# A change to a kernel

A Trainium2 kernel in raw Bass. Each change is traced through the code before it is run; then its result is given, and at the end why.

## The inputs

From the reference program:

~~~python
kernel_name = 'mk_recurrent_d1_jaxref_r4_8a5df0'
~~~

The reference program's inputs, by name, type and shape:

~~~text
L0_attn_hidden_states: float32 [8, 512, 512]
L0_attn_Wqkv_w: float32 [4096, 512]
L0_attn_Wqkv_b: float32 [4096]
L0_attn_lambda_q1: float32 [128]
L0_attn_lambda_k1: float32 [128]
L0_attn_lambda_q2: float32 [128]
L0_attn_lambda_k2: float32 [128]
L0_attn_subln_w: float32 [256]
L0_attn_out_w: float32 [512, 2048]
L0_attn_out_b: float32 [512]
L0_ffn_weight: float32 [512, 512]
L0_ffn_bias: float32 [512]
~~~

## The kernel

This version passes the check below. Parts that the changes do not touch are left out, as marked.

~~~python
import math
from collections import namedtuple
from contextlib import ExitStack
import concourse.bass as bass
from concourse import mybir
F32 = mybir.dt.float32
F16 = mybir.dt.float16
BF16 = mybir.dt.bfloat16
I32 = mybir.dt.int32
ALU = mybir.AluOpType
ACT = mybir.ActivationFunctionType
AX = mybir.AxisListType
MAX_REDUCE = bass.bass_isa.ReduceOp.max
P = 128
B, S, HID = 8, 512, 512
NT = S // P
NC = HID // P
G = 4
CH = 4096
D = 128
E = 2 * D
QC, KC, VC = 0, 16, 24
OC = 16
STEPS = 8
NS = G * STEPS
LAYER = 1
LAMBDA_INIT = 0.8 - 0.6 * math.exp(-0.3 * LAYER)
EPS = 1e-5
HID_ROOT = math.sqrt(HID) * 1.001
EXP_MASK = 0x7F800000
X_SCALE = 16.0
ON_SCALE = 2.0 ** 11
SQ_SCALE = 2.0 ** -4 / ON_SCALE
MASKED = -2.0 ** 126
BIG = 2.0 ** 127
AHEAD = 2
PH = 4 - AHEAD
ROUND = (22 << 23) + (1 << 22)
QUANT = 6
QLINKS = 5
QUANT_AT = {(s + ds, slot): [(k + a, op) for a, op in ops] for s, k in ((1, 0), (3, 2)) for ds, slot, ops in (
    (0, "maxima", [(0, 0), (0, 1), (0, 2), (0, 3)]),
    (0, "projected", [(0, 4), (0, 5), (1, 0), (1, 1), (1, 2), (1, 3)]),
    (1, "projected", [(1, 4), (1, 5)]))}
NORM_AT = {7: range(NT)}
X_STEP = 5
FFN_STEP = 20
W_STEP = STEPS
PROJ_AT = range(STEPS)
PROJ = [("k", 0), ("k", 1), ("q", 0), ("q", 1), ("q", 2), ("q", 3), ("v", 0), ("v", 1)]
LAST_PIECES = [[(0, 1), (1, 2), (2, 3), (3, 4), (4, 6), (6, 9), (9, 12), (12, 16)], [(0, 16)]]
LAST_STEP = 3 * STEPS - 2
def schedule(has_prev, has_next):
    steps = [[] for _ in range(NS)]
    for g in (1, 2, 3):
        at = PROJ_AT if g < 3 else (0, 0, 1, 1, 2, 3, 3, 4)
        for s, (kind, j) in zip(at, PROJ):
            steps[(g - 1) * STEPS + s].append((kind, g, j))
    for k in range(NT):
        if has_prev:
            steps[2 * k + 1].append(("out", 0, k))
        first = FFN_STEP + k if has_next else LAST_STEP + 2 * k
        steps[first + 1].append(("ffn", 0, k))
    if has_next:
        last = 3 * STEPS
        for s, (kind, j) in zip(PROJ_AT, PROJ):
            steps[last + s].append((kind, 0, j))
    else:
        pieces = [(k, p) for k in range(NT - 2) for p in range(len(LAST_PIECES[k]))]
        for s, (k, p) in enumerate(pieces):
            steps[LAST_STEP + s].insert(0, ("last", p, k))
    return steps
PROLOGUE = [(kind, 0, j) for kind, j in PROJ]
X_SPLIT = {16: 0, 18: 1, 21: 2, 22: 3}
X_TURN = {21: (0, 1), 22: (2,), 23: (3,)}
Fill = namedtuple("Fill", "kind g j n hi v ffn gate out bank prev")
def plan():
    n = hi = v = ffn = 0
    used, held, bank = [-1, -1], None, 1
    rows = []
    for b in range(-1, B):
        steps = schedule(b > 0, b < B - 1) if b >= 0 else [PROLOGUE]
        for step in steps:
            row = []
            for kind, g, j in step:
                gate = 4 * b + j
                out = 4 * b + (j if kind == "last" else j - NT)
                bank = held if kind == "last" and g else 1 - (bank if held is None else held)
                row.append(Fill(kind, g, j, n, hi, v, ffn, gate, out, bank, used[bank]))
                if kind == "last":
                    held = bank if LAST_PIECES[j][g][1] < OC else None
                used[bank] = n
                n += 1
                hi += kind in ("q", "k")
                v += kind == "v"
                ffn += kind == "ffn"
            rows.append(row)
    end = []
    for k in (NT - 2, NT - 1):
        bank = 1 - bank
        end.append(Fill("out", 0, k, n, 0, 0, 0, 0, (B - 1) * NT + k, bank, used[bank]))
        used[bank] = n
        n += 1
    return rows[0], rows[1:], end
FIRST, PLAN, END = plan()
LAST_FFN = [-1] + [f.n for row in PLAN for f in row if f.kind == "ffn"]
assert len(FIRST) % 2 == 0
NSTEPS = B * NS
def place(n):
    return n // NS, n % NS // STEPS, n % STEPS, (n % STEPS // 2 + 1) * P
def fill_of(kind, b, g, j):
    rows = [FIRST, *PLAN]
    lo = max(0, b * NS + 1 - (NS // 4 if g == 0 and kind in ("q", "k", "v") else 0))
    for row in rows[lo:lo + NS + NS // 4]:
        for f in row:
            if (f.kind, f.g, f.j) == (kind, g, j):
                return f.n
    raise KeyError((kind, b, g, j))
WB = 2 * NC * G
OB = OC * HID // 512
SETUP_BANKS = 4
def setup_order():
    order = [("w", n) for n in range(8)]
    i = 0
    for n in range(8, WB):
        order.append(("w", n))
        if n % 3 == 2 and n >= 14:
            order.append(("fill", i))
            i += 1
    return order + [("fill", m) for m in range(i, len(PROLOGUE))] + [("scores", 0)] + [("o", n) for n in range(OB)] \
        + [("ahead", 0)]
def build(nc, x_d, wqkv_d, bqkv_d, lq1_d, lk1_d, lq2_d, lk2_d, sub_d, ow_d, ob_d, fw_d, fb_d, out_d):
# ... lines 133 to 135 left out
    with ctx:
        def sb(name, shape, dt):
            return ctx.enter_context(nc.sbuf_tensor(name, shape, dt))
        def sem(name):
            return ctx.enter_context(nc.semaphore(name))
        wqkv = sb("wqkv", [P, 2, NC, CH], F16)
        wout = sb("wout", [P, 2, OC, HID], F16)
        wffn = sb("wffn", [P, NC, HID], BF16)
        xT = sb("xT", [P, 2, NC, S], F16)
        heads = sb("heads", [P, 8192], F32)
        qkv = sb("qkv", [P, 8192], F32)
        oT = heads[:].bitcast(F16).rearrange("p (c s t) -> p c s t", s=2, c=OC)
        qkv16 = qkv[:].bitcast(F16).rearrange("p (u n) -> p u n", u=2)
        qT = [qkv16[:, u, 0:4096].rearrange("p (s c t) -> p s c t", s=2, c=4) for u in range(2)]
        kT = [qkv16[:, u, 4096:6144].rearrange("p (s c t) -> p s c t", s=2, c=2) for u in range(2)]
        vv = [qkv16[:, u, 6144:8192].rearrange("p (s k e) -> p s k e", s=2, k=NT) for u in range(2)]
        xin = sb("xin", [P, NT, HID], F32)
        aq = sb("aq", [P, NT, HID], BF16)
        aqT = sb("aqT", [P, NC, P], BF16)
        gate = sb("gate", [P, NT, HID], F32)
        pp = sb("pp", [P, S], F32)
        ph = sb("ph", [P, PH, 2 * S], F16)
        pT = sb("pT", [P, AHEAD, 2 * NT, P], F16)
        on = sb("on", [P, 2, 2, 2, P], F16)
        junk = sb("junk", [P, E], BF16)
        v32 = sb("v32", [P, 2, E], F32)
        res = sb("res", [P, HID], F32)
        xres = sb("xres", [P, HID], F32)
        ident = sb("ident", [P, P], F32)
        mask = sb("mask", [P, S], BF16)
        vbias = sb("vbias", [P, G, E], F32)
        obias = sb("obias", [P, HID], F32)
        fbias = sb("fbias", [P, HID], F32)
        bnat = v32[0:34, 0, 0:P]
        lam4, lam2 = pp, v32[:, 1, :]
        t2 = v32[:].rearrange("p a e -> p (a e)")
        xh = [t[:].bitcast(F16).rearrange("p (s h) -> p s h", s=2) for t in (res, xres)]
        spare = pT[:, 1, :, :].rearrange("p c t -> p (c t)").bitcast(F32)
        bT = spare[:, 0:34]
        babs, bgrp, bound = [spare[:, 64 + 32 * t:96 + 32 * t].rearrange("p (g c) -> p g c", g=G) for t in range(3)]
        amax = sb("amax", [P, G, 8], F32)
        scl = sb("scl", [P, G, 8], F32)
        bsc = sb("bsc", [P, G, 8], F32)
        ssc = sb("ssc", [P, 16], F32)
        small = sb("small", [P, 64], F32)
        neglam, sigma, cout = small[:, 0:1], small[:, 1:2], small[:, 2:3]
        eg = small[:, 4:8]
        subs = small[:, 8:10]
        minushalf = small[:, 10:11]
        eps = small[:, 11:12]
# ... lines 186 to 204 left out
        ps = ctx.enter_context(nc.psum_tensor("ps", [P, 8, 512], F32))
# ... lines 206 to 216 left out
        res_free = sem("res_free")
# ... lines 218 to 245 left out
        oT_done = [sem(f"oT_done{h}") for h in range(2)]
        fill_done = sem("fill_done")
        fill_hi = sem("fill_hi")
        fill_free = sem("fill_free")
# ... lines 250 to 252 left out
        tanh_one = sem("tanh_one")
        gate_done = sem("gate_done")
        gated = sem("gated")
        summed = sem("summed")
        stat1 = sem("stat1")
        stat2 = sem("stat2")
        veps = sem("veps")
        rstd_done = sem("rstd_done")
        centred = sem("centred")
        xn_done = sem("xn_done")
        xh_hi = sem("xh_hi")
        xh_lo = sem("xh_lo")
        xT_done = [sem(f"xT_done{u}") for u in range(2)]
        aT_done = sem("aT_done")
        wT_done = sem("wT_done")
        q_link = sem("q_link")
        step_done = sem("step_done")
        q_added = sem("q_added")
        round_done = sem("round_done")
        q_done = sem("q_done")
        block = ctx.enter_context(nc.Block())
        def wait(eng, s, value):
            if isinstance(value, int) and value <= 0:
                return
            eng.wait_ge(s, value)
        def slot(kind, n):
            t = n if kind == "w" else n + 4
            base = qkv if t < 8 else heads
            return base[:, (t % 8) * 1024:(t % 8 + 1) * 1024].rearrange("p (a n) -> p a n", a=2)
        def setup_bank(m):
            return ps[:, 4 + m % SETUP_BANKS, :]
        def tile_chunk(n):
            g, kind = n // 4, n % 4
            return [KC + 2 * g, QC + 4 * g, QC + 4 * g + 2, VC + 2 * g][kind]
        def chunk_of(kind, g, j):
            return {"q": QC + 4 * g, "k": KC + 2 * g, "v": VC + 2 * g}[kind] + j
        def scol(kind, g, j):
            return {"k": 0, "q": 2, "v": 6}[kind] + (j if kind != "v" else 0)
        def dst(kind, g, j, part):
            return (qT if kind == "q" else kT)[g % 2][:, part, j, :]
        @block.sync
        def _(sp):
            sp.dma_start(bnat[0:32, :], bqkv_d.rearrange("(c p) -> c p", p=P)).then_inc(ld_small, 16)
            sp.dma_start(bnat[32:34, :], sub_d.rearrange("(c p) -> c p", p=P)).then_inc(ld_small, 16)
            def load_w(n):
                c = tile_chunk(n)
                sp.dma_start(slot("w", n), wqkv_d[c * P:(c + 2) * P, :].rearrange("(a p) h -> p a h", p=P))\
                  .then_inc(ld_w[n], 16)
            sp.dma_start(xin[:], x_v[0]).then_inc(ld_x, 16)
            for n, v in enumerate((lq1_d, lk1_d, lq2_d, lk2_d)):
                sp.dma_start(lam4[:, n * D:(n + 1) * D], v.partition_broadcast(P)).then_inc(ld_lam, 16)
            for n in range(4):
                load_w(n)
            sp.dma_start(vbias[:].rearrange("p g e -> p (g e)"),
                         bqkv_d[VC * P:CH].partition_broadcast(P)).then_inc(ld_bias, 16)
            sp.dma_start(obias[:], ob_d.partition_broadcast(P)).then_inc(ld_bias, 16)
            sp.dma_start(fbias[:], fb_d.partition_broadcast(P)).then_inc(ld_bias, 16)
            def transpose_x(n):
                k = n % NT
                sp.wait_ge(xh_lo, n + 1)
                sp.dma_start_transpose(xT[:, :, :, k * P:(k + 1) * P].rearrange("p s a t -> p (s a) t"),
                                       xh[n % 2].rearrange("p s h -> p (s h)")).then_inc(xT_done[n % 2], 16)
            for k in range(NT):
                transpose_x(k)
            for n in range(4, 16):
                load_w(n)
            sp.dma_start(gate[:], fw_d.rearrange("(k p) h -> p k h", p=P)).then_inc(ld_fw, 16)
            for n in range(8):
                sp.wait_ge(su_sq, n // 4 + 2)
                sp.wait_ge(su_pe, 2 * (n + 5))
                nb, half = n // 2, n % 2
                sp.dma_start(slot("o", n), ow_d[nb * P:(nb + 1) * P, half * 1024:(half + 1) * 1024]
                             .rearrange("p (a n) -> p a n", a=2)).then_inc(ld_ow[n], 16)
            def transpose_p(n):
                w = place(n)[3]
                wait(sp, ph_lo, n + 1)
                wait(sp, pv_done, n - AHEAD + 1)
                sp.dma_start_transpose(pT[:, n % AHEAD, 0:2 * w // P, :], ph[:, n % PH, 0:2 * w])\
                  .then_inc(pT_done[n % AHEAD], 16)
            def transpose_o(n):
                b, g, r, _ = place(n)
                i, h = r // 2, r % 2
                wait(sp, on_lo, n + 1)
                if b and g == 0:
                    sp.wait_ge(fill_done, fill_of("out", b, 0, i) + 1)
                c = 4 * g + 2 * h
                sp.dma_start_transpose(oT[:, c:c + 2, :, i * P:(i + 1) * P].rearrange("p c s t -> p (c s) t"),
                                       on[:, h].rearrange("p c s t -> p (c s t)")).then_inc(oT_done[h], 16)
            def residual(b, k):
                sp.dma_start(xres[:], x_v[b, :, k, :]).then_inc(ld_res, 16)
            def store(b, k):
                sp.wait_ge(summed, b * NT + k + 1)
                sp.dma_start(out_v[b, :, k, :], res[:]).then_inc(res_free, 16)
            for n in range(AHEAD - 1):
                transpose_p(n)
            for n in range(NSTEPS):
                b, s = n // NS, n % NS
                if n + AHEAD - 1 < NSTEPS:
                    transpose_p(n + AHEAD - 1)
                if n == NSTEPS - 1:
                    store(b, 0)
                    residual(b, 1)
                if n:
                    transpose_o(n - 1)
                if s == X_STEP and b + 1 < B:
                    sp.wait_ge(q_done, b * NT + 2 * NT if b else NT)
                    sp.dma_start(xin[:], x_v[b + 1]).then_inc(ld_x, 16)
                if b == 0 and W_STEP < s <= W_STEP + NT:
                    k = s - W_STEP - 1
                    sp.wait_ge(q_done, NT + k + 1)
                    sp.dma_start_transpose(wffn[:, :, k * P:(k + 1) * P], gate[:, k, :].bitcast(BF16)[:, 0:HID])\
                      .then_inc(wT_done, 16)
                for k in X_TURN.get(s, ()) if b + 1 < B else ():
                    if k == 0:
                        sp.wait_ge(fill_done, fill_of("v", b, G - 1, 1) + 1)
                    transpose_x((b + 1) * NT + k)
                for f in PLAN[n + 1] if n + 1 < NSTEPS else ():
                    if f.kind == "ffn":
                        sp.wait_ge(q_done, b * NT + (NT if b else 0) + f.j + 1)
                        wait(sp, fill_done, LAST_FFN[f.gate] + 1)
                        sp.dma_start_transpose(aqT[:], aq[:, f.j, :]).then_inc(aT_done, 16)
                if s == 0 and b:
                    for u in range(2):
                        sp.wait_ge(xT_done[u], 16 * (b + 1) * NT // 2)
                    residual(b - 1, 0)
                if b and s in (3, 5, 7, 9):
                    store(b - 1, (s - 3) // 2)
                    if s < 9:
                        residual(b - 1, (s - 1) // 2)
                if b == B - 1 and s == LAST_STEP:
                    residual(b, 0)
            transpose_o(NSTEPS - 1)
            for k in range(1, NT):
                if k > 1:
                    residual(B - 1, k)
                store(B - 1, k)
            sp.wait_ge(res_free, 16 + 16 * B * NT)
        @block.tensor
        def _(pe):
            mm, tr = nc.tensor.matmul, nc.tensor.transpose
            def split3(out, pairs, start=True, stop=True):
                n = len(pairs)
                for j, ((ah, al), (bh, bl)) in enumerate(pairs):
                    mm(out, ah, bh, start=start and j == 0, stop=False)
                    mm(out, ah, bl, start=False, stop=False)
                    last = mm(out, al, bh, start=False, stop=stop and j == n - 1)
                return last
            def fill(f):
                kind, g, j = f.kind, f.g, f.j
                wait(pe, fill_free, f.prev + 1)
                bank = fbank[f.bank]
                if kind in ("q", "k"):
                    c = chunk_of(kind, g, j)
                    ch = slice(c * P, (c + 1) * P)
                    last = split3(bank, [((wqkv[:, 0, a, ch], wqkv[:, 1, a, ch]), (xT[:, 0, a, :], xT[:, 1, a, :]))
                                         for a in range(NC)])
                elif kind == "v":
                    c = chunk_of(kind, g, 0)
                    ch = slice(c * P, (c + 2) * P)
                    for half in range(2):
                        tok = slice((2 * j + half) * P, (2 * j + half + 1) * P)
                        last = split3(bank[:, half * E:(half + 1) * E],
                                      [((xT[:, 0, a, tok], xT[:, 1, a, tok]), (wqkv[:, 0, a, ch], wqkv[:, 1, a, ch]))
                                       for a in range(NC)])
                elif kind == "ffn":
                    for a in range(NC):
                        last = mm(bank, aqT[:, a, :], wffn[:, a, :], start=a == 0, stop=a == NC - 1)
                else:
                    tok = slice(j * P, (j + 1) * P)
                    pairs = [((oT[:, c, 0, tok], oT[:, c, 1, tok]), (wout[:, 0, c, :], wout[:, 1, c, :]))
                             for c in range(OC)]
                    first, end = LAST_PIECES[j][g] if kind == "last" else (0, OC)
                    heads_in = f.out // NT * (G * NT) + j + 1
                    if first < OC - 4:
                        for h in range(2):
                            pe.wait_ge(oT_done[h], 16 * (heads_in + (G - 2) * NT))
                        last = split3(bank, pairs[first:min(end, OC - 4)], start=first == 0, stop=False)
                    if end == OC:
                        for h in range(2):
                            pe.wait_ge(oT_done[h], 16 * (heads_in + (G - 1) * NT))
                        last = split3(bank, pairs[OC - 4:], start=False)
                last.then_inc(fill_done, 1)
            def scores(n):
                b, g, r, w = place(n)
                i, h = r // 2, r % 2
                if r < 2 and n >= 2:
                    pe.wait_ge(fill_free, fill_of("q", b, g, 2 * h + 1) + 1)
                wait(pe, ph_lo, n - 1)
                for m in range(2):
                    q, k = qT[g % 2], kT[g % 2]
                    tok = slice(i * P, w)
                    out = sc_ps[n % 2][:, m, 0:w]
                    qh, ql = q[:, 0, 2 * h + m, tok], q[:, 1, 2 * h + m, tok]
                    mm(out, qh, k[:, 0, m, 0:w], start=True, stop=False)
                    mm(out, qh, k[:, 1, m, 0:w], start=False, stop=False)
                    last = mm(out, ql, k[:, 0, m, 0:w], start=False, stop=True)
                last.then_inc(scores_done, 1)
            def attend(n):
                b, g, r, w = place(n)
                i, u, t = r // 2, n % 2, n % AHEAD
                if r in (0, 4):
                    pe.wait_ge(v_lo, 8 * b + 2 * g + (1 if r == 0 else 2))
                pe.wait_ge(pT_done[t], 16 * (n // AHEAD + 1))
                wait(pe, on_lo, n - 1)
                v = vv[g % 2]
                split3(o_ps[u], [((pT[:, t, k, :], pT[:, t, i + 1 + k, :]), (v[:, 0, k, :], v[:, 1, k, :]))
                                 for k in range(i + 1)]).then_inc(pv_done, 1)
            pe.wait_ge(consts, 10)
            pe.wait_ge(ld_small, 32)
            tr(ps[:, 7, 0:34], bnat, ident[0:34, 0:34]).then_inc(su_bT, 1)
            pe.wait_ge(su_link, 1)
            for kind, n in setup_order():
                if kind == "fill":
                    if n == 0:
                        for u in range(2):
                            pe.wait_ge(xT_done[u], 16 * NT // 2)
                        pe.wait_ge(su_free, 8)
                    fill(FIRST[n])
                    continue
                if kind == "scores":
                    pe.wait_ge(fill_free, len(PROLOGUE) - 4)
                    scores(0)
                    continue
                if kind == "ahead":
                    pe.wait_ge(su_free, WB + OB)
                    pe.wait_ge(fill_free, len(PROLOGUE) - 2)
                    for a in range(1, AHEAD):
                        scores(a)
                    continue
                m = n + (WB if kind == "o" else 0)
                pe.wait_ge((ld_w if kind == "w" else ld_ow)[n // 2], 16)
                wait(pe, su_free, m - (SETUP_BANKS - 1))
                for c in range(4):
                    last = tr(setup_bank(m)[:, c * P:(c + 1) * P], slot(kind, n // 2)[:, n % 2, c * P:(c + 1) * P], ident[:])
                last.then_inc(su_pe, 1)
            for n in range(NSTEPS):
                b, s = n // NS, n % NS
                if n + AHEAD < NSTEPS:
                    scores(n + AHEAD)
                for f in PLAN[n]:
                    if f.kind == "k" and f.g == 0 and f.j == 0:
                        for u in range(2):
                            pe.wait_ge(xT_done[u], 16 * (b + 2) * NT // 2)
                    elif f.kind == "ffn":
                        pe.wait_ge(wT_done, 16 * NT)
                        pe.wait_ge(aT_done, 16 * (f.gate + 1))
                    fill(f)
                attend(n)
            for f in END:
                fill(f)
        @block.scalar
        def _(act):
            run = nc.scalar.activation
            act.wait_ge(su_req, 1)
            run(lamv[:, 2:4], lamv[:, 0:2], ACT.Exp).then_inc(su_exp, 1)
            def square(n):
                t, a = n // 2, n % 2
                act.wait_ge(ld_w[t], 16)
                c, col = tile_chunk(t) + a, 2 * (t % 4) + a
                ins = run(wqkv[:, 0, :, c * P:(c + 1) * P], slot("w", t)[:, a, :].rearrange("p (a n) -> p a n", a=NC),
                          ACT.Square, accum_out=amax[:, t // 4, col:col + 1])
                if n % 8 == 7:
                    ins.then_inc(su_sq, 1)
            def w_high(n):
                t, a = n // 2, n % 2
                act.wait_ge(su_scale, t // 4 + 1)
                act.wait_ge(su_pe, n + 1)
                c, col = tile_chunk(t) + a, 2 * (t % 4) + a
                run(wqkv[:, 0, :, c * P:(c + 1) * P], setup_bank(n).rearrange("p (a n) -> p a n", a=NC),
                    ACT.Copy, scale=scl[:, t // 4, col:col + 1]).then_inc(su_hi, 1)
            def o_square(t):
                act.wait_ge(ld_ow[t], 16)
                nb, c0 = t // 2, t % 2 * 8
                ins = run(wout[:, 0, c0:c0 + 8, nb * P:(nb + 1) * P],
                          slot("o", t).rearrange("p a (c n) -> p (a c) n", n=P), ACT.Square,
                          accum_out=oamax[:, t:t + 1])
                if t == 7:
                    ins.then_inc(su_sq, 1)
            def o_high(n):
                act.wait_ge(su_scale, G + 1)
                act.wait_ge(su_pe, WB + n + 1)
                nb, c0 = n // 4, n % 4 * 4
                v = setup_bank(WB + n).rearrange("p (c e n) -> p e c n", c=2, e=2)
                w = wout[:, 0, c0:c0 + 4, nb * P:(nb + 1) * P].rearrange("p (c e) n -> p e c n", e=2)
                for e in range(2):
                    last = run(w[:, e], v[:, e], ACT.Copy, scale=subs[:, e:e + 1])
                last.then_inc(su_hi, 1)
            def fill(f):
                kind, g, j, n = f.kind, f.g, f.j, f.n
                bank = fbank[f.bank]
                if kind in ("q", "k"):
                    act.wait_ge(fill_done, n + 1)
                    run(dst(kind, g, j, 0), bank, ACT.Identity, bias=bsc[:, g, scol(kind, g, j):scol(kind, g, j) + 1])\
                        .then_inc(fill_hi, 1)
                elif kind == "v":
                    act.wait_ge(fill_free, n + 1)
                    run(vv[g % 2][:, 0, 2 * j:2 * j + 2, :], v32[:], ACT.Copy).then_inc(v_hi, 1)
                elif kind == "ffn":
                    act.wait_ge(fill_free, n + 1)
                    wait(act, gate_done, f.gate)
                    wait(act, v_lo, f.v)
                    run(t2, gate[:, j, :], ACT.Tanh, scale=0.5).then_inc(tanh_done, 1)
            def exps(n):
                u, w = n % 2, place(n)[3]
                wait(act, eps_done, n - 5)
                for a, m in enumerate((1, 0)):
                    act.wait_ge(max_done, 2 * n + a + 1)
                    sc = sc_ps[u][:, m, 0:w]
                    if m == 0:
                        wait(act, comb_done, n)
                    run(sc if m else pp[:, 0:w], sc, ACT.Exp, bias=ebias[:, u, m:m + 1], scale=-1.0,
                        accum_out=psum_l[:, n % 6, m:m + 1]).then_inc(exp_done, 1)
            def p_hi(n):
                u, w = n % 2, place(n)[3]
                act.wait_ge(comb_done, n + 1)
                if n >= PH:
                    act.wait_ge(pT_done[(n - PH) % AHEAD], 16 * ((n - PH) // AHEAD + 1))
                run(ph[:, n % PH, 0:w], sc_ps[u][:, 1, 0:w], ACT.Copy, scale=sigma).then_inc(ph_hi, 1)
            def square_o(n):
                act.wait_ge(pv_done, n + 1)
                run(junk[:], o_ps[n % 2], ACT.Square, scale=SQ_SCALE, accum_out=sumsq[:, n % 2:n % 2 + 1])\
                    .then_inc(sq_done, 1)
            def normalised(n):
                h = n % 2
                act.wait_ge(norm_done, n + 1)
                wait(act, oT_done[h], 16 * (n // 2))
                run(on[:, h, :, 0, :], o_ps[h].rearrange("p (c t) -> p c t", c=2), ACT.Copy,
                    scale=norm[:, n % 6, 1:2]).then_inc(on_hi, 1)
            def x_hi(n):
                act.wait_ge(xn_done, n + 1)
                if n >= 2:
                    act.wait_ge(xT_done[n % 2], 16 * (n // 2))
                if n % NT == 0 and n:
                    act.wait_ge(res_free, 16 + 16 * (n - NT))
                    act.wait_ge(q_done, 2 * NT)
                run(xh[n % 2][:, 0, :], xin[:, n % NT, :], ACT.Copy, scale=X_SCALE).then_inc(xh_hi, 1)
            for n in range(4):
                square(n)
            for k in range(NT):
                x_hi(k)
            for n in range(4, 8):
                square(n)
            for kind, n in setup_order():
                if kind == "fill":
                    fill(FIRST[n])
                elif kind == "w":
                    if n >= WB - 8:
                        o_square(n - (WB - 8))
# ... lines 601 to 612 left out
            def layer_norm(k, n):
                act.wait_ge(centred, n + 1)
                run(xin[:, k, :], xin[:, k, :], ACT.Identity, scale=rstd[:, n % NT, 1:2], bias=rstd[:, n % NT, 2:3])\
                    .then_inc(xn_done, 1)
            for n in range(NSTEPS):
                b, s = n // NS, n % NS
                late = n and any(f.kind == "out" for f in PLAN[n - 1])
                if n and not late:
                    square_o(n - 1)
                if n + AHEAD - 1 < NSTEPS:
                    p_hi(n + AHEAD - 1)
                if late:
# ... lines 625 to 638 left out
        def _(dve):
            ts, tt, stt = nc.vector.tensor_scalar, nc.vector.tensor_tensor, nc.vector.scalar_tensor_tensor
            links = [0]
            def link(ins):
                links[0] += 1
                ins.then_inc(su_link, 1)
                dve.wait_ge(su_link, links[0])
            def power_scale(out, value, power, done=None):
                link(ts(value, value, 2.0 ** -30, None, ALU.max))
                link(ts(value.bitcast(I32), value.bitcast(I32), EXP_MASK, None, ALU.bitwise_and))
                last = ts(out.bitcast(I32), value.bitcast(I32), -1.0, float((254 + power) << 23), ALU.mult, ALU.add)
                if done is not None:
                    last.then_inc(done, 1)
                    last = nc.vector.memset(apart, 0.0)
                link(last)
            def quantise(op, src, q1, q2, out, n):
                def blk(v):
                    return v.rearrange("p (a n) -> p a n", n=32)
                def wide(v):
                    return v.unsqueeze(2).broadcast_to([P, 16, 32])
                bits, base = am[:].bitcast(I32), n * QLINKS
                if op == 0:
                    wait(dve, round_done, n)
                    ts(q1.bitcast(I32), src.bitcast(I32), EXP_MASK, None, ALU.bitwise_and).then_inc(q_link, 1)
                elif op == 1:
                    nc.vector.tensor_reduce(out=am[:, 0, :], in_=blk(src), axis=AX.X, op=ALU.max,
                                            apply_absolute_value=True).then_inc(q_link, 1)
                elif op == 2:
                    wait(dve, q_link, base + 2)
                    ts(bits[:, 1, :], bits[:, 0, :], EXP_MASK, None, ALU.bitwise_and).then_inc(q_link, 1)
                    wait(dve, q_link, base + 3)
                    ts(bits[:, 2, :], bits[:, 1, :], float(ROUND - (2 << 23)), None, ALU.add).then_inc(q_link, 1)
                elif op == 3:
                    wait(dve, q_link, base + 4)
# ... lines 673 to 678 left out
                else:
                    wait(dve, q_link, base + 5)
                    stt(out=blk(out), in0=wide(am[:, 1, :]), scalar=-1.5, in1=blk(q2), op0=ALU.mult,
                        op1=ALU.max).then_inc(q_done, 1)
            dve.wait_ge(su_bT, 1)
            link(nc.vector.tensor_copy(bT, ps[:, 7, 0:34]))
# ... lines 685 to 706 left out
            def w_low(n):
                t, a = n // 2, n % 2
                dve.wait_ge(su_hi, n + 1)
                c, col = tile_chunk(t) + a, 2 * (t % 4) + a
                stt(out=wqkv[:, 1, :, c * P:(c + 1) * P], in0=setup_bank(n).rearrange("p (a n) -> p a n", a=NC),
                    scalar=scl[:, t // 4, col:col + 1], in1=wqkv[:, 0, :, c * P:(c + 1) * P],
                    op0=ALU.mult, op1=ALU.subtract).then_inc(su_free, 1)
            def o_bound():
                dve.wait_ge(su_sq, G + 1)
                nc.vector.tensor_reduce(out=otmp[:, 1:2], in_=bT[:, 32:34], axis=AX.X, op=ALU.max,
                                        apply_absolute_value=True)
                nc.vector.tensor_reduce(out=otmp[:, 0:1], in_=oamax[:, 0:8], axis=AX.X, op=ALU.max).then_inc(su_req, 1)
            def o_scales():
                dve.wait_ge(su_red, G + 1)
                link(tt(otmp[:, 4:5], otmp[:, 2:3], otmp[:, 3:4], ALU.mult))
                power_scale(otmp[:, 5:6], otmp[:, 4:5], 14)
                ts(subs, bT[:, 32:34], otmp[:, 5:6], 1.0 - LAMBDA_INIT, ALU.mult, ALU.mult).then_inc(su_scale, 1)
                link(nc.vector.reciprocal(otmp[:, 6:7], otmp[:, 5:6]))
                ts(obias[:], obias[:], 0.5, None, ALU.mult)
                link(ts(cout, otmp[:, 6:7], 0.5 / ON_SCALE, None, ALU.mult))
            def o_low(n):
                dve.wait_ge(su_hi, WB + n + 1)
                nb, c0 = n // 4, n % 4 * 4
                v = setup_bank(WB + n).rearrange("p (c e n) -> p e c n", c=2, e=2)
                w = [wout[:, part, c0:c0 + 4, nb * P:(nb + 1) * P].rearrange("p (c e) n -> p e c n", e=2)
                     for part in range(2)]
                for e in range(2):
                    last = stt(out=w[1][:, e], in0=v[:, e], scalar=subs[:, e:e + 1], in1=w[0][:, e],
                               op0=ALU.mult, op1=ALU.subtract)
                last.then_inc(su_free, 1)
# ... lines 737 to 743 left out
            def lambdas():
                dve.wait_ge(su_exp, 1)
                link(tt(lamv[:, 4:5], lamv[:, 2:3], lamv[:, 3:4], ALU.subtract))
                link(ts(lamv[:, 5:6], lamv[:, 4:5], LAMBDA_INIT, None, ALU.add))
                link(ts(neglam, lamv[:, 5:6], -1.0, None, ALU.mult))
                link(tt(lamv[:, 6:7], lamv[:, 5:6], neglam, ALU.max))
                link(ts(lamv[:, 7:8], lamv[:, 6:7], float(S), 1.0, ALU.mult, ALU.add))
                power_scale(sigma, lamv[:, 7:8], 14)
            def layer_norm(k, n, loaded):
                wait(dve, xn_done, n - NT + 1)
                if k == 0:
                    wait(dve, ld_x, loaded)
                nc.vector.bn_stats(stats[:, n % NT, :], xin[:, k, :]).then_inc(stat1, 1)
                wait(dve, stat1, n + 1)
                nc.vector.memset(apart, 0.0)
                nc.vector.bn_aggr(mv[:, n % NT, :], stats[:, n % NT, :]).then_inc(stat2, 1)
            def quantise_x(b, k, op):
                if (k, op) == (0, 0):
                    wait(dve, v_lo, STEPS * b + 2)
                    wait(dve, gate_done, b * NT)
                quantise(op, xin[:, k, :], t2 if b else res[:], xin[:, k, :], aq[:, k, :], b * NT + k + (NT if b else 0))
            def quantise_w(k, op):
                if (k, op) == (0, 0):
                    dve.wait_ge(ld_fw, 16)
                quantise(op, gate[:, k, :], res[:], xres[:], gate[:, k, :].bitcast(BF16)[:, 0:HID], NT + k)
            def fill(f):
                kind, g, j, n = f.kind, f.g, f.j, f.n
                bank = fbank[f.bank]
                if kind in ("q", "k"):
                    dve.wait_ge(fill_hi, f.hi + 1)
                    c = scol(kind, g, j)
                    stt(out=dst(kind, g, j, 1), in0=bank, scalar=bsc[:, g, c:c + 1], in1=dst(kind, g, j, 0),
                        op0=ALU.add, op1=ALU.subtract).then_inc(fill_free, 1)
                elif kind == "v":
                    dve.wait_ge(fill_done, n + 1)
                    wait(dve, v_lo, f.v)
                    wait(dve, gate_done, f.ffn)
                    tt(v32[:], bank.rearrange("p (a e) -> p a e", a=2),
                       vbias[:, g, :].unsqueeze(1).broadcast_to([P, 2, E]), ALU.add).then_inc(fill_free, 1)
                elif kind == "ffn":
                    dve.wait_ge(fill_done, n + 1)
                    wait(dve, gated, f.gate - NT + 1)
                    tt(gate[:, j, :], bank, fbias[:], ALU.add).then_inc(fill_free, 1)
                elif kind == "last" and LAST_PIECES[j][g][1] < OC:
                    dve.wait_ge(fill_done, n + 1)
                    nc.vector.memset(apart, 0.0).then_inc(fill_free, 1)
                else:
                    dve.wait_ge(fill_done, n + 1)
                    dve.wait_ge(res_free, 16 * (f.out + 1))
                    stt(out=res[:], in0=bank, scalar=cout, in1=obias[:], op0=ALU.mult, op1=ALU.add)\
                        .then_inc(fill_free, 1)
            def maxima(n, m):
                b, g, r, w = place(n)
                u = n % 2
                dve.wait_ge(scores_done, n + 1)
                c = 4 * g + 2 * (r % 2) + m
                sc = sc_ps[u][:, m, 0:w]
                nc.vector.tensor_tensor_reduce(sc, sc, mask[:, S - w:S], ssc[:, c:c + 1], BIG, ALU.add, ALU.min,
                                               ebias[:, u, m:m + 1]).then_inc(max_done, 1)
            def combine(n):
                u, w = n % 2, place(n)[3]
                dve.wait_ge(coef_done, n + 1)
                stt(out=sc_ps[u][:, 1, 0:w], in0=sc_ps[u][:, 1, 0:w], scalar=coef[:, u:u + 1], in1=pp[:, 0:w],
                    op0=ALU.mult, op1=ALU.add).then_inc(comb_done, 1)
            def p_lo(n):
                u, w = n % 2, place(n)[3]
                dve.wait_ge(ph_hi, n + 1)
                stt(out=ph[:, n % PH, w:2 * w], in0=sc_ps[u][:, 1, 0:w], scalar=sigma, in1=ph[:, n % PH, 0:w],
                    op0=ALU.mult, op1=ALU.subtract).then_inc(ph_lo, 1)
            def normalised_lo(n):
                h = n % 2
                dve.wait_ge(on_hi, n + 1)
                stt(out=on[:, h, :, 1, :], in0=o_ps[h].rearrange("p (c t) -> p c t", c=2),
                    scalar=norm[:, n % 6, 1:2], in1=on[:, h, :, 0, :], op0=ALU.mult, op1=ALU.subtract)\
                    .then_inc(on_lo, 1)
            for k in range(NT):
                layer_norm(k, k, 16)
                if k == 0:
                    lambdas()
                dve.wait_ge(rstd_done, k + 1)
                ts(xin[:, k, :], xin[:, k, :], mv[:, k, 0:1], rstd[:, k, 1:2], ALU.subtract, ALU.mult)\
                    .then_inc(xn_done, 1)
            def x_lo(n):
                dve.wait_ge(xh_hi, n + 1)
                stt(out=xh[n % 2][:, 1, :], in0=xin[:, n % NT, :], scalar=X_SCALE, in1=xh[n % 2][:, 0, :],
                    op0=ALU.mult, op1=ALU.subtract).then_inc(xh_lo, 1)
            for k in range(NT):
                x_lo(k)
            dve.wait_ge(ld_bias, 48)
            dve.wait_ge(res_free, 16)
            for kind, n in setup_order():
                if kind == "fill":
                    fill(FIRST[n])
                    if n == len(PROLOGUE) - 2:
                        o_bound()
                elif kind == "scores":
                    maxima(0, 1)
# ... lines 841 to 855 left out
            def prepare(b, s, slot):
                for k, op in QUANT_AT.get((s, slot), ()):
                    quantise_x(b, k, op)
                if b == 0 and W_STEP <= s < W_STEP + NT:
                    for op in range(4) if slot == "maxima" else range(4, QUANT):
                        quantise_w(s - W_STEP, op)
                for k in NORM_AT.get(s, ()) if slot == "projected" and b + 1 < B else ():
                    layer_norm(k, (b + 1) * NT + k, (b + 2) * 16)
            for n in range(NSTEPS):
                b, s = n // NS, n % NS
                late = [f for f in PLAN[n - 1] if f.kind == "out"] if n else []
                if n + AHEAD - 1 < NSTEPS:
                    combine(n + AHEAD - 1)
                if n + AHEAD < NSTEPS and not late:
# ... lines 870 to 891 left out
        def _(pool):
# ... lines 893 to 901 left out
            for v, value in ((eps, EPS), (minushalf, -0.5), (half, 0.5), (root_hid, HID_ROOT), (one, 1.0), (minusone, -1.0)):
                nc.gpsimd.memset(v, value).then_inc(consts, 1)
            nc.gpsimd.memset(res[:], 0.0).then_inc(res_free, 16)
            pool.wait_ge(consts, 10)
            def round_off(src, q1, q2, n):
                wait(pool, step_done, n + 1)
                pt(q2, src, q1, ALU.add).then_inc(q_added, 1)
                wait(pool, q_added, n + 1)
                pt(q2, q2, q1, ALU.subtract).then_inc(round_done, 1)
            def root(n):
                m, r = mv[:, n % NT, :], rstd[:, n % NT, :]
                wait(pool, stat2, n + 1)
                pt(r[:, 0:1], m[:, 1:2], eps, ALU.add).then_inc(veps, 1)
                wait(pool, veps, n + 1)
                pt(r[:, 1:2], r[:, 0:1], minushalf, ALU.pow).then_inc(rstd_done, 1)
                wait(pool, rstd_done, n + 1)
                nc.gpsimd.tensor_scalar(r[:, 2:3], m[:, 0:1], r[:, 1:2], minusone, ALU.mult, ALU.mult).then_inc(centred, 1)
            links = [0]
            def link(ins):
                links[0] += 1
                ins.then_inc(su_pool, 1)
                pool.wait_ge(su_pool, links[0])
            def bounds(g):
                b = bound[:, g, :]
                pool.wait_ge(su_sq, g + 1)
                pool.wait_ge(su_req, 1)
                link(pt(b, amax[:, g, :], half.broadcast_to([P, 8]), ALU.pow))
                link(pt(b, b, root_hid.broadcast_to([P, 8]), ALU.mult))
                link(pt(b, b, babs[:, g, :], ALU.add))
                nc.gpsimd.partition_all_reduce(amax[:, g, :], b, P, MAX_REDUCE).then_inc(su_red, 1)
# ... lines 932 to 936 left out
            def round_x(b, k):
                round_off(xin[:, k, :], t2 if b else res[:], xin[:, k, :], b * NT + k + (NT if b else 0))
            def v_low(g, j, nv):
                pool.wait_ge(v_hi, nv + 1)
                pt(vv[g % 2][:, 1, 2 * j:2 * j + 2, :], v32[:], vv[g % 2][:, 0, 2 * j:2 * j + 2, :],
                   ALU.subtract).then_inc(v_lo, 1)
# ... lines 943 to 947 left out
            def gating(f):
                pool.wait_ge(tanh_done, f.gate + 1)
                pt(t2, t2, one.broadcast_to([P, HID]), ALU.add).then_inc(tanh_one, 1)
                pool.wait_ge(tanh_one, f.gate + 1)
                pt(gate[:, f.j, :], t2, gate[:, f.j, :], ALU.mult).then_inc(gate_done, 1)
            def finish(f):
                pool.wait_ge(fill_free, f.n + 1)
                pt(res[:], res[:], gate[:, f.j, :], ALU.mult).then_inc(gated, 1)
                pool.wait_ge(gated, f.out + 1)
                pool.wait_ge(ld_res, (f.out + 1) * 16)
                pt(res[:], res[:], xres[:], ALU.add).then_inc(summed, 1)
            def eps_of(n):
                g = place(n)[1]
                l1, l2, nr = psum_l[:, n % 6, 0:1], psum_l[:, n % 6, 1:2], norm[:, n % 6, :]
                pool.wait_ge(exp_done, 2 * n + 2)
                pt(recip[:], l2, minusone, ALU.pow).then_inc(recip_done, 1)
                pool.wait_ge(recip_done, n + 1)
                nc.gpsimd.tensor_scalar(coef[:, n % 2:n % 2 + 1], recip[:], l1, neglam, ALU.mult, ALU.mult)\
                  .then_inc(coef_done, 1)
                wait(pool, on_lo, n - 5)
                nc.gpsimd.tensor_scalar(nr[:, 0:1], l1, l1, eg[:, g:g + 1], ALU.mult, ALU.mult).then_inc(eps_done, 1)
            def norm_of(n):
                nr = norm[:, n % 6, :]
                pool.wait_ge(sq_done, n + 1)
                pool.wait_ge(eps_done, n + 1)
                pt(var[:], nr[:, 0:1], sumsq[:, n % 2:n % 2 + 1], ALU.add).then_inc(var_done, 1)
                pool.wait_ge(var_done, n + 1)
                pt(nr[:, 1:2], var[:], minushalf, ALU.pow).then_inc(norm_done, 1)
# ... lines 976 to 1003 left out
_INS = ["L0_attn_hidden_states", "L0_attn_Wqkv_w", "L0_attn_Wqkv_b", "L0_attn_lambda_q1", "L0_attn_lambda_k1",
        "L0_attn_lambda_q2", "L0_attn_lambda_k2", "L0_attn_subln_w", "L0_attn_out_w", "L0_attn_out_b",
        "L0_ffn_weight", "L0_ffn_bias"]
def kernel(**inputs):
# ... lines 1008 to 1013 left out
    for name in _INS:
        a = _np.ascontiguousarray(inputs[name])
        arrays[f"in_{name}"] = a
        args.append(nc.dram_tensor(f"in_{name}", a.shape, _mybir.dt.from_np(a.dtype), kind="ExternalInput").ap())
    args.append(nc.dram_tensor("out_x", (B, S, HID), F32, kind="ExternalOutput").ap())
# ... lines 1019 to 1022 left out
~~~

## The check

Each version is built for the chip and then run in the instruction-level simulator with its race detector on. The run must end, and the outputs must be finite and agree with the reference within bounds. A version can fail by a data race, a semaphore race, a deadlock, NaN or inf, wrong values, a read of memory that it has not written, or a refusal by the build. The simulator fills memory that was never written with NaN and refuses most reads of bytes that still belong to an earlier tile.

## Change 1, to the kernel above

~~~diff
--- before.py
+++ after.py
@@ -38,29 +38,28 @@
 ROUND = (22 << 23) + (1 << 22)
 QUANT = 6
 QLINKS = 5
+W_STEP = 5
+X_STEP = 5
+FFN_STEP = 10
 QUANT_AT = {(s + ds, slot): [(k + a, op) for a, op in ops] for s, k in ((1, 0), (3, 2)) for ds, slot, ops in (
     (0, "maxima", [(0, 0), (0, 1), (0, 2), (0, 3)]),
     (0, "projected", [(0, 4), (0, 5), (1, 0), (1, 1), (1, 2), (1, 3)]),
     (1, "projected", [(1, 4), (1, 5)]))}
 NORM_AT = {7: range(NT)}
-X_STEP = 5
-FFN_STEP = 20
-W_STEP = STEPS
-PROJ_AT = range(STEPS)
+PROJ_AT = tuple(range(STEPS))
 PROJ = [("k", 0), ("k", 1), ("q", 0), ("q", 1), ("q", 2), ("q", 3), ("v", 0), ("v", 1)]
 LAST_PIECES = [[(0, 1), (1, 2), (2, 3), (3, 4), (4, 6), (6, 9), (9, 12), (12, 16)], [(0, 16)]]
 LAST_STEP = 3 * STEPS - 2
 def schedule(has_prev, has_next):
     steps = [[] for _ in range(NS)]
     for g in (1, 2, 3):
-        at = PROJ_AT if g < 3 else (0, 0, 1, 1, 2, 3, 3, 4)
+        at = (None, PROJ_AT, PROJ_AT[:6] + (7, 8), (0, 1, 1, 2, 3, 3, 4, 5))[g]
         for s, (kind, j) in zip(at, PROJ):
             steps[(g - 1) * STEPS + s].append((kind, g, j))
     for k in range(NT):
         if has_prev:
             steps[2 * k + 1].append(("out", 0, k))
-        first = FFN_STEP + k if has_next else LAST_STEP + 2 * k
-        steps[first + 1].append(("ffn", 0, k))
+        steps[FFN_STEP + k].append(("ffn", 0, k))
     if has_next:
         last = 3 * STEPS
         for s, (kind, j) in zip(PROJ_AT, PROJ):
@@ -71,8 +70,8 @@
             steps[LAST_STEP + s].insert(0, ("last", p, k))
     return steps
 PROLOGUE = [(kind, 0, j) for kind, j in PROJ]
-X_SPLIT = {16: 0, 18: 1, 21: 2, 22: 3}
-X_TURN = {21: (0, 1), 22: (2,), 23: (3,)}
+X_SPLIT = {15: 0, 17: 1, 18: 2, 19: 3}
+X_TURN = {21: (0, 1), 22: (2, 3)}
 Fill = namedtuple("Fill", "kind g j n hi v ffn gate out bank prev")
 def plan():
     n = hi = v = ffn = 0
@@ -103,7 +102,6 @@
         n += 1
     return rows[0], rows[1:], end
 FIRST, PLAN, END = plan()
-LAST_FFN = [-1] + [f.n for row in PLAN for f in row if f.kind == "ffn"]
 assert len(FIRST) % 2 == 0
 NSTEPS = B * NS
 def place(n):
@@ -151,7 +149,6 @@
         vv = [qkv16[:, u, 6144:8192].rearrange("p (s k e) -> p s k e", s=2, k=NT) for u in range(2)]
         xin = sb("xin", [P, NT, HID], F32)
         aq = sb("aq", [P, NT, HID], BF16)
-        aqT = sb("aqT", [P, NC, P], BF16)
         gate = sb("gate", [P, NT, HID], F32)
         pp = sb("pp", [P, S], F32)
         ph = sb("ph", [P, PH, 2 * S], F16)
@@ -169,7 +166,10 @@
         bnat = v32[0:34, 0, 0:P]
         lam4, lam2 = pp, v32[:, 1, :]
         t2 = v32[:].rearrange("p a e -> p (a e)")
+        aqT = [t[:].bitcast(BF16)[:, u * HID:(u + 1) * HID].rearrange("p (a t) -> p a t", a=NC)
+               for t in (xres, res) for u in range(2)]
         xh = [t[:].bitcast(F16).rearrange("p (s h) -> p s h", s=2) for t in (res, xres)]
+        xh += [aq[:, 2 * u:2 * u + 2, :].bitcast(F16) for u in range(2)]
         spare = pT[:, 1, :, :].rearrange("p c t -> p (c t)").bitcast(F32)
         bT = spare[:, 0:34]
         babs, bgrp, bound = [spare[:, 64 + 32 * t:96 + 32 * t].rearrange("p (g c) -> p g c", g=G) for t in range(3)]
@@ -262,8 +262,8 @@
         xn_done = sem("xn_done")
         xh_hi = sem("xh_hi")
         xh_lo = sem("xh_lo")
-        xT_done = [sem(f"xT_done{u}") for u in range(2)]
-        aT_done = sem("aT_done")
+        xT_done = [sem(f"xT_done{k}") for k in range(NT)]
+        aT_done = [sem(f"aT_done{k}") for k in range(NT)]
         wT_done = sem("wT_done")
         q_link = sem("q_link")
         step_done = sem("step_done")
@@ -311,7 +311,7 @@
                 k = n % NT
                 sp.wait_ge(xh_lo, n + 1)
                 sp.dma_start_transpose(xT[:, :, :, k * P:(k + 1) * P].rearrange("p s a t -> p (s a) t"),
-                                       xh[n % 2].rearrange("p s h -> p (s h)")).then_inc(xT_done[n % 2], 16)
+                                       xh[k].rearrange("p s h -> p (s h)")).then_inc(xT_done[k], 16)
             for k in range(NT):
                 transpose_x(k)
             for n in range(4, 16):
@@ -352,8 +352,6 @@
                 if n == NSTEPS - 1:
                     store(b, 0)
                     residual(b, 1)
-                if n:
-                    transpose_o(n - 1)
                 if s == X_STEP and b + 1 < B:
                     sp.wait_ge(q_done, b * NT + 2 * NT if b else NT)
                     sp.dma_start(xin[:], x_v[b + 1]).then_inc(ld_x, 16)
@@ -363,17 +361,10 @@
                     sp.dma_start_transpose(wffn[:, :, k * P:(k + 1) * P], gate[:, k, :].bitcast(BF16)[:, 0:HID])\
                       .then_inc(wT_done, 16)
                 for k in X_TURN.get(s, ()) if b + 1 < B else ():
-                    if k == 0:
-                        sp.wait_ge(fill_done, fill_of("v", b, G - 1, 1) + 1)
+                    sp.wait_ge(fill_done, fill_of("v", b, G - 1, k // 2) + 1)
                     transpose_x((b + 1) * NT + k)
-                for f in PLAN[n + 1] if n + 1 < NSTEPS else ():
-                    if f.kind == "ffn":
-                        sp.wait_ge(q_done, b * NT + (NT if b else 0) + f.j + 1)
-                        wait(sp, fill_done, LAST_FFN[f.gate] + 1)
-                        sp.dma_start_transpose(aqT[:], aq[:, f.j, :]).then_inc(aT_done, 16)
                 if s == 0 and b:
-                    for u in range(2):
-                        sp.wait_ge(xT_done[u], 16 * (b + 1) * NT // 2)
+                    sp.wait_ge(xT_done[1], 16 * (b + 1))
                     residual(b - 1, 0)
                 if b and s in (3, 5, 7, 9):
                     store(b - 1, (s - 3) // 2)
@@ -381,6 +372,18 @@
                         residual(b - 1, (s - 1) // 2)
                 if b == B - 1 and s == LAST_STEP:
                     residual(b, 0)
+                for k in {FFN_STEP - 1: (0, 1), FFN_STEP: (2, 3)}.get(s, ()):
+                    if k == 0:
+                        sp.wait_ge(q_done, (b + 1) * NT + (NT if b else 0))
+                    if k == 2:
+                        sp.wait_ge(res_free, 16 + 16 * b * NT)
+                    sp.dma_start_transpose(aqT[k], aq[:, k, :]).then_inc(aT_done[k], 16)
+                if b and s < STEPS and s % 2:
+                    continue
+                if b and 0 < s <= STEPS:
+                    transpose_o(n - 2)
+                if n:
+                    transpose_o(n - 1)
             transpose_o(NSTEPS - 1)
             for k in range(1, NT):
                 if k > 1:
@@ -416,7 +419,7 @@
                                        for a in range(NC)])
                 elif kind == "ffn":
                     for a in range(NC):
-                        last = mm(bank, aqT[:, a, :], wffn[:, a, :], start=a == 0, stop=a == NC - 1)
+                        last = mm(bank, aqT[j][:, a, :], wffn[:, a, :], start=a == 0, stop=a == NC - 1)
                 else:
                     tok = slice(j * P, (j + 1) * P)
                     pairs = [((oT[:, c, 0, tok], oT[:, c, 1, tok]), (wout[:, 0, c, :], wout[:, 1, c, :]))
@@ -464,8 +467,8 @@
             for kind, n in setup_order():
                 if kind == "fill":
                     if n == 0:
-                        for u in range(2):
-                            pe.wait_ge(xT_done[u], 16 * NT // 2)
+                        for k in range(NT):
+                            pe.wait_ge(xT_done[k], 16)
                         pe.wait_ge(su_free, 8)
                     fill(FIRST[n])
                     continue
@@ -491,11 +494,11 @@
                     scores(n + AHEAD)
                 for f in PLAN[n]:
                     if f.kind == "k" and f.g == 0 and f.j == 0:
-                        for u in range(2):
-                            pe.wait_ge(xT_done[u], 16 * (b + 2) * NT // 2)
+                        for k in range(NT):
+                            pe.wait_ge(xT_done[k], 16 * (b + 2))
                     elif f.kind == "ffn":
                         pe.wait_ge(wT_done, 16 * NT)
-                        pe.wait_ge(aT_done, 16 * (f.gate + 1))
+                        pe.wait_ge(aT_done[f.j], 16 * (b + 1))
                     fill(f)
                 attend(n)
             for f in END:
@@ -580,12 +583,10 @@
                     scale=norm[:, n % 6, 1:2]).then_inc(on_hi, 1)
             def x_hi(n):
                 act.wait_ge(xn_done, n + 1)
-                if n >= 2:
-                    act.wait_ge(xT_done[n % 2], 16 * (n // 2))
                 if n % NT == 0 and n:
                     act.wait_ge(res_free, 16 + 16 * (n - NT))
                     act.wait_ge(q_done, 2 * NT)
-                run(xh[n % 2][:, 0, :], xin[:, n % NT, :], ACT.Copy, scale=X_SCALE).then_inc(xh_hi, 1)
+                run(xh[n % NT][:, 0, :], xin[:, n % NT, :], ACT.Copy, scale=X_SCALE).then_inc(xh_hi, 1)
             for n in range(4):
                 square(n)
             for k in range(NT):
@@ -825,7 +826,7 @@
                     .then_inc(xn_done, 1)
             def x_lo(n):
                 dve.wait_ge(xh_hi, n + 1)
-                stt(out=xh[n % 2][:, 1, :], in0=xin[:, n % NT, :], scalar=X_SCALE, in1=xh[n % 2][:, 0, :],
+                stt(out=xh[n % NT][:, 1, :], in0=xin[:, n % NT, :], scalar=X_SCALE, in1=xh[n % NT][:, 0, :],
                     op0=ALU.mult, op1=ALU.subtract).then_inc(xh_lo, 1)
             for k in range(NT):
                 x_lo(k)
~~~

### Trace

1. Hunks in order.
 - Constants: `W_STEP` 8→5, `FFN_STEP` 20→10. Group 2 goes to offsets 0–5,7,8; group 3 to 0,1,1,2,3,3,4,5. The ffn fill goes to row `FFN_STEP + k` in every batch.
 - `X_SPLIT` becomes 15,17,18,19; `X_TURN` becomes 21:(0,1), 22:(2,3). `LAST_FFN` is dropped.
 - `aqT`: its own buffer goes; four halves of `xres` (k=0,1) and `res` (k=2,3) replace it. `xh` grows to four: `res`, `xres`, `aq[0:2]`, `aq[2:4]`.
 - `xT_done` and `aT_done` become four semaphores each.
 - sync: `transpose_o` moves to the end of a step and is paired in steps 1–8 of b≥1; new waits for `transpose_x`, `residual` and the `aqT` transposes.
 - tensor: per-k waits. scalar and vector: `xh[n % NT]`; the wait on `xT_done` in `x_hi` goes.

2. Views. `res` is [P,512] F32, so its BF16 view has 1024 columns and `u*HID:(u+1)*HID` gives two [P,4,128] tiles starting at bytes 0 and 1024. Both are 32-byte aligned, and the dtype has 2 bytes, as the Trainium skill's DMA page asks of a transpose. `aq[:, 2u:2u+2, :]` in F16 is [P,2,512], contiguous, so `"p s h -> p (s h)"` holds. SBUF shrinks; five semaphores are added net. Legal.

3. Schedule. Group 2: k0@8, k1@9, q0..q3@10–13, v0@15, v1@16. Group 3: k0@16, k1,q0@17, q1@18, q2,q3@19, v0@20, v1@21. `scores(16)` at tensor step 14 needs q1@11; `scores(17)` at step 15 needs q3@13; `scores(24)` at step 22 needs q1@18. `attend(16)` needs `v_lo` of v0 from row 15, and `attend(20)` needs v1 from row 16. Can row 15's v wait on `attend(16)`? The DVE part waits `fill_done`, `v_lo` f.v and `gate_done` f.ffn = 4(b+1), whose ffn rows are 10–13; all precede. Writes to `kT[1]` at row 16 follow `scores(15)` at step 13. No cycle in the printed lines.

4. Is `xT` overwritten early? The turn of k=0,1 at SP step 21 waits `fill_of("v", b, G - 1, 0) + 1`. Every k and q fill of group 3 has a smaller n, and v0 reads tokens 0–255. v1, still open, reads tokens 256–511, columns that k=0,1 do not write. k=2,3 wait for v1. The Trainium skill's tensor engine page says matmuls complete in program order, so one count covers earlier fills. SP step 22 has already passed `pv_done` 22, hence row 21 is done. Closed.

5. `xres` as `aqT[0]`, `aqT[1]`, written at SP step 9.
 - b=0: `quantise_w` uses `res` and `xres` in steps 5–8. The `wT` block at s=9 has k=3 and waits `q_done` 8, earlier in the same queue iteration; the later explicit wait of 4 alone would not do, but 8 has passed.
 - b≥1: `residual(b-1,3)` at s=7 is read by Pool; `store(b-1,3)` at s=9 waits `summed` 4b before the transposes. The wait `q_done` (b+2)*NT covers all of `aq`.
 Closed by the order within the iteration.

6. `res` as `aqT[2]`, `aqT[3]`, written at step 10. The wait is `res_free` 16+16*b*NT. b=0: 16, the memset; `quantise_w` ended by `q_done` 8. b=1: 80, which needs four completed stores of batch 0, the last issued at s=9. The full count means the data has been read. Closed.

7. Who overwrites `aqT` later? `x_hi` k=0 at s=15 writes `res`, read by ffn rows 12 and 13. ACT's own ffn fill waits `fill_free` for row 13, and DVE raised it after `fill_done`. k=1 at 17 writes `xres`, rows 10 and 11. ACT's loop is partly left out; the fills are taken as issued in row order. In the last batch `residual(b,0)` at s=22 writes `xres`; SP has passed `pv_done` 22 in `transpose_p`, after rows 10 and 11 on the tensor engine. The "last" write to `res` at row 29 follows `fill_done`.

8. `aq` as `xh[2]`, `xh[3]`. Written at 18 and 19; earlier readers are the `aqT` transposes, completed before `aT_done[k]` lets ffn run, then `fill_free` to ACT. The next writer, quantise op 5 in steps 1–4 of the next batch, follows row 24, where PE waits all four `xT_done` at 16*(b+2); DVE waits `fill_done` of those fills. `xh[0]` and `xh[1]` are the same; `residual(b-1,0)` waits `xT_done[1]` 16*(b+1), transposes of batches 0..b, right. In the prologue PE waits 16 on each before the first fill. The removed `x_hi` wait is replaced by having four buffers and this chain.

9. `transpose_o`, b≥1. s=0 turns n-1. s=1 skips; s=2 turns n-2 and n-1; s=7 skips; s=8 turns offsets 6 and 7; s=9 turns 8. None is lost or doubled. Waits: s=2 waits out 0 (row 1); s=4 out 1 (row 3); s=8 out 3 (row 7), all in the past. Does ACT starve? `normalised(n)` waits `oT_done[h]` 16*(n//2). For offset 2 that is the transpose of offset 0, issued at SP step 2; step 2 needs `p_lo(3)`, `attend(1)` and `on_lo` of offset 1, none of which needs `normalised(2)`. Offset 3 needs offset 1, also step 2; offset 4 needs offset 2, at step 4, after `store` at step 3, which waits out 0 of row 1. Offset 8 needs offset 6, at SP step 8. No cycle.
 Each `oT_done[h]` has one transpose in flight, since `on[:, h]` is rewritten only after the full count.

10. Gate timing. ffn row 10+j writes `gate[:, j]`; DVE waits `gated` f.gate-3, whose out rows are 1–7. For b=0 the `wffn` transposes read `gate`; PE waits `wT_done` 64 before any ffn matmul, then DVE follows `fill_done`. `aT_done[f.j]` at 16*(b+1) matches one transpose per batch; j=0 is issued at SP step 9 for row 10, j=2 at step 10 for row 12. PE does not run ahead into a wait that SP cannot serve: SP step 10 needs `attend(9)` and store 3, whose out is row 7.

11. Overlap of `quantise_w` with `NORM_AT` at step 7, b=0. DVE runs w ops 0–3, then 4 and 5, then `layer_norm`. Pool's `round_off` and `root` must be taken in that order; a `root` ahead of the round would wait on `stat2` behind op 4. Pool's loop is left out, so this rests unproved. `xin` for batch 1 is loaded at s=5 after `q_done` 4, and `quantise_w` does not touch `xin`.

12. End of the run: `store(b,0)` at the last step, `transpose_o(NSTEPS - 2)`, then `transpose_o(NSTEPS - 1)`; the END fills wait `oT_done` 16*127 (k=2) and the full 16*128 (k=3). `last` k=1 at row 30 waits `res_free` of that store, issued at SP step 31 ahead of the moved `transpose_o`; nothing there depends on it. Bank hold steps 22–29 no longer meet ffn fills; `plan` recomputes `prev`.

13. Weighing. No printed line gives a race, a lost count or a cycle. The riskiest new access is the `aqT[0]` transpose into `xres` at step 9, closed for b=0 by the `q_done` 8 wait of the `wT` block and for b≥1 by `summed` in `store`. The residual risk is a hang from Pool's unseen order at step 7. The forecast is a pass.

Verdict before the run: it passes the check (chance of passing: 77 in 100).

### Result

The version passed the check. It also gave the right result on a Trainium2 chip.

## Why change 1 passed

A near version failed with a semaphore race:

~~~text
SemaphoreRace: SP (I-177) increments semaphore 182:aT_done0 from 16 to 32 and is not ordered after PE (I-2458)'s wait for it >= 16, which can be met by SP (I-169) (incremented it to 16) and also by this update: on hardware the wait may pass after either.
~~~

From that version to this one (the hunks that bear on the fault; 9 others are left out):

~~~diff
--- before.py
+++ after.py
@@ -262,6 +263,6 @@
         xh_hi = sem("xh_hi")
         xh_lo = sem("xh_lo")
-        xT_done = [sem(f"xT_done{u}") for u in range(2)]
-        aT_done = [sem(f"aT_done{u}") for u in range(2)]
+        xT_done = [sem(f"xT_done{k}") for k in range(NT)]
+        aT_done = [sem(f"aT_done{k}") for k in range(NT)]
         wT_done = sem("wT_done")
         q_link = sem("q_link")
@@ -379,5 +378,5 @@
                     if k == 2:
                         sp.wait_ge(res_free, 16 + 16 * b * NT)
-                    sp.dma_start_transpose(aqT[k], aq[:, k, :]).then_inc(aT_done[k % 2], 16)
+                    sp.dma_start_transpose(aqT[k], aq[:, k, :]).then_inc(aT_done[k], 16)
                 if b and s < STEPS and s % 2:
                     continue
@@ -496,9 +495,9 @@
                 for f in PLAN[n]:
                     if f.kind == "k" and f.g == 0 and f.j == 0:
-                        for u in range(2):
-                            pe.wait_ge(xT_done[u], 16 * (b + 2) * NT // 2)
+                        for k in range(NT):
+                            pe.wait_ge(xT_done[k], 16 * (b + 2))
                     elif f.kind == "ffn":
                         pe.wait_ge(wT_done, 16 * NT)
-                        pe.wait_ge(aT_done[f.j % 2], 16 * (f.gate // 2 + 1))
+                        pe.wait_ge(aT_done[f.j], 16 * (b + 1))
                     fill(f)
                 attend(n)
~~~

The place most easily broken is the count on the `aqT` transposes. SP issues k=0,1 at step 9 and k=2,3 at step 10.

In the near version `.then_inc(aT_done[k % 2], 16)` put k=0 and k=2 on one semaphore, while PE waited `16 * (f.gate // 2 + 1)`, which is 16 for the first ffn. That fits I-169 (to 16) and I-177 (16 to 32). At SP step 10 of batch 0 the newest relevant wait is `pv_done` 10, so `attend(9)`; PE's ffn wait stands in row 10. `res_free` 16 is met by the memset. Nothing puts the second increment after the wait, or after the first increment.

The rule is in the message, and the Trainium skill's DMA page agrees: two DMAs in flight on one semaphore can fill a count early, so one semaphore per slot avoids this.

Here `aT_done[k]` with `16 * (b + 1)` gives one increment per semaphore per batch. The next, at step 9 (k=0,1) or 10 (k=2,3) of batch b+1, follows `transpose_p`'s `pv_done` wait for at least 32(b+1)+9, and thus an `attend` that PE issued long after rows 10 to 13 of batch b.

Before the change, a single `aqT` was protected by `wait(sp, fill_done, LAST_FFN[f.gate] + 1)`, which held each transpose behind the previous ffn fill.

The trace in hindsight. The forecast was right. One detail of step 8 is off: for the k and q fills DVE waits `fill_hi`, not `fill_done`; ACT raises `fill_hi` only after its own wait on `fill_done`, so the order it claims holds.

Step 10 comes nearest to the deciding point: "`aT_done[f.j]` at 16*(b+1) matches one transpose per batch". It gives the count but does not show that the next batch's increment is ordered after PE's wait or after the increment which that wait counted. Step 4's reasoning, that SP step 22 has passed `pv_done` 22, supplies the missing order when carried to step 9 of the next batch. Step 13 named the `xres` overwrite as riskiest, where the near run broke on the semaphore.

Steps 7 and 11 rested on left-out ACT and Pool loops. The pass settles the doubt about Pool's order at step 7 for the simulated run, and the chip gave the right result too.

To carry over. When several DMAs issued close together share a semaphore, check that each later increment is ordered, for every wait for a lower count, after that wait or after the increments it counted; if not, give each in-flight buffer its own semaphore and check the reuse across batches.
